# Carrying the cell state to the next step on the Scalar engine instead of the Vector engine, with the semaphores that go with it

A Trainium2 kernel in raw Bass, reviewed for correctness before it was run.

## The reference

~~~python
import numpy as np
import jax
import jax.numpy as jnp
def _softmax(x, axis=-1):
    return jax.nn.softmax(x, axis=axis)
def _gelu(x):
    return jax.nn.gelu(x, approximate=True)
def _silu(x):
    return jax.nn.silu(x)
def _sigmoid(x):
    return jax.nn.sigmoid(x)
def _layernorm(x, axis=-1, eps=1e-05):
    m = jnp.mean(x, axis=axis, keepdims=True)
    v = jnp.var(x, axis=axis, keepdims=True)
    return (x - m) / jnp.sqrt(v + eps)
def _scatter_add(tgt, idx, src, axis=0):
    return tgt.at[idx].add(src)
def _segment_sum(src, seg, n):
    return jax.ops.segment_sum(src, seg, n)
kernel_name = 'mk_cond_resid_d1_seqx_r2_bba3f0'
def setup_inputs(seed: int=0):
    np.random.seed(seed)
    _w = jnp.asarray
    def _rec_inputs():
        import jax
        import jax.numpy as jnp
        _rk = jax.random.key(seed)
        x = -0.000125 + 0.9999 * jax.random.normal(jax.random.fold_in(_rk, 1), (16, 512, 512), jnp.float32)
        _lenS = 512 - jax.random.randint(jax.random.fold_in(_rk, 7), (16,), 0, max(1, 512 // 4) + 1, jnp.int32)
        _lenS2 = 512 - jax.random.randint(jax.random.fold_in(_rk, 8), (16,), 0, max(1, 512 // 4) + 1, jnp.int32)
        cond_1024 = -0.00493535 + 1.00056 * jax.random.normal(jax.random.fold_in(_rk, 11), (16, 512), jnp.float32)
        return (x, cond_1024)
    x, cond_1024 = _rec_inputs()
    def _L0_cond_setup():
        import jax, jax.numpy as jnp
        import numpy as np
        import math
        N, T, D, H = (64, 256, 512, 512)
        key = jax.random.key(seed)
        k1, k2, k3, k4 = jax.random.split(key, 4)
        x = jax.random.normal(k1, (N, T, D), dtype=jnp.float32)
        h0 = jax.random.normal(k2, (N, H), dtype=jnp.float32)
        Wx = jax.random.normal(k3, (D, 4 * H), dtype=jnp.float32) / math.sqrt(D)
        Wh = jax.random.normal(k4, (H, 4 * H), dtype=jnp.float32) / math.sqrt(H)
        b = jnp.zeros((4 * H,), dtype=jnp.float32)
        return {'x': x, 'h0': h0, 'Wx': Wx, 'Wh': Wh, 'b': b}
    _L0_cond_all = _L0_cond_setup()
    _L0_cond_in = {k: v for k, v in _L0_cond_all.items() if k in ('Wx', 'Wh', 'b')}
    del _L0_cond_all
    return {'x': x, 'cond_1024': cond_1024, 'L0_cond_Wx': _L0_cond_in['Wx'], 'L0_cond_Wh': _L0_cond_in['Wh'], 'L0_cond_b': _L0_cond_in['b']}
def reference(x, cond_1024, L0_cond_Wx, L0_cond_Wh, L0_cond_b):
    import jax
    import jax.numpy as jnp
    def _L0_cond_ref(x, h0, Wx, Wh, b):
        import jax, jax.numpy as jnp
        import numpy as np
        import math
        N, T, D, H = (64, 256, 512, 512)
        Hdim = h0.shape[1]
        xW = jnp.einsum('ntd,dg->ntg', x, Wx) + b
        def step(carry, xw_t):
            prev_h, prev_c = carry
            a = xw_t + prev_h @ Wh
            i = jax.nn.sigmoid(a[:, :Hdim])
            f = jax.nn.sigmoid(a[:, Hdim:2 * Hdim])
            o = jax.nn.sigmoid(a[:, 2 * Hdim:3 * Hdim])
            g = jnp.tanh(a[:, 3 * Hdim:])
            next_c = f * prev_c + i * g
            next_h = o * jnp.tanh(next_c)
            return ((next_h, next_c), next_h)
        c0 = jnp.zeros_like(h0)
        _, hs = jax.lax.scan(step, (h0, c0), jnp.swapaxes(xW, 0, 1))
        return jnp.swapaxes(hs, 0, 1)
    x = x + _L0_cond_ref(x, cond_1024, L0_cond_Wx, L0_cond_Wh, L0_cond_b)
    return x
_drawn_inputs = setup_inputs
def setup_inputs(seed=0):
    import zlib
    import numpy as np
    out = dict(_drawn_inputs(seed))
    spreads = {'L0_cond_b': (0.0, 0.1)}
    factors = {}
    for name, (base, spread) in spreads.items():
        noise = np.random.default_rng([zlib.crc32(name.encode()), seed]).standard_normal(out[name].shape)
        drawn = base * np.exp(spread * noise) if base else spread * noise
        out[name] = jnp.asarray(drawn.astype(out[name].dtype))
    for name, factor in factors.items():
        out[name] = (out[name] * factor).astype(out[name].dtype)
    return out
~~~

## The kernel before

This version passed the check below.

~~~python
from contextlib import ExitStack
import concourse.bass as bass
from concourse import mybir
ALU = mybir.AluOpType
ACT = mybir.ActivationFunctionType
AX = mybir.AxisListType
F32 = mybir.dt.float32
F16 = mybir.dt.float16
BF16 = mybir.dt.bfloat16
I32 = mybir.dt.int32
TINY = 2.0 ** -60
H_SCALE = 2.0 ** 13
G, Q, C, B = 4, 4, 4, 16
NG = 2
CHUNK = 16
QUARTER = 4
QUARTERS = CHUNK // QUARTER
PE_LOW = 3
LATE_PAIRS = {0: 4, 5: 5, 6: 6, 9: 7}
GATE_ORDER = (3, 1, 0, 2)
def lstm_kernel(nc, x, h0, wx, wh, bias, out):
    P, T = out.shape[0], out.shape[1]
    F = C * B
    CHUNKS = T // CHUNK
    HALF = CHUNK // 2
    GL = 256
    assert P == 128 and T % CHUNK == 0 and CHUNKS >= 2 and x.shape[1] == T // 2
    with ExitStack() as ctx:
        def sb(name, shape, dt):
            return ctx.enter_context(nc.sbuf_tensor(name, shape, dt))
        def psum(name, shape, dt):
            return ctx.enter_context(nc.psum_tensor(name, shape, dt))
        def sem(name):
            return ctx.enter_context(nc.semaphore(name))
        w32 = {k: sb(f"{k}32", [128, C, NG * Q, GL], F32) for k in ("wx", "wh")}
        w_high = {k: sb(f"{k}_high", [128, C, NG * Q, GL], F16) for k in ("wx", "wh")}
        w_low = {k: sb(f"{k}_low", [128, C, NG * Q, GL], F16) for k in ("wx", "wh")}
        b_rows = sb("b_rows", [128, NG, GL], F32)
        h0_feat = sb("h0_feat", [128, C, B], F32)
        ones = sb("ones", [128, 128], F32)
        ones_16 = sb("ones_16", [128, 128], BF16)
        diagonal = sb("diagonal", [128, 128], I32)
        minus_unit = sb("minus_unit", [128, 128], F16)
        wx_units = [sb(f"wx_unit{k}", [128, 128], F32) for k in range(2)]
        w_tops = sb("w_tops", [128, 2, C], F32)
        tops = sb("tops", [128, 3], F32)
        bounds = sb("bounds", [128, 3], F32)
        exponents = sb("exponents", [128, 3], I32)
        scale_bits = sb("scale_bits", [128, 3], I32)
        inverse_bits = sb("inverse_bits", [128, 3], I32)
        wx_scale, wh_scale, h0_scale = (scale_bits[:, n:n + 1].bitcast(F32) for n in range(3))
        wx_inverse, wh_inverse = (inverse_bits[:, n:n + 1].bitcast(F32) for n in range(2))
        half_scale = sb("half_scale", [128, 2], F32)
        top_scale = sb("top_scale", [128, 1], F32)
        one_gate = sb("one_gate", [128, 1], F32)
        h0_cap = sb("h0_cap", [128, 1], F32)
        factors = sb("factors", [128, 2], F32)
        h0_scaling = sb("h0_scaling", [128, 1], F32)
        step_inverse = sb("step_inverse", [128, 2], F32)
        mask_base = sb("mask_base", [128, 2], F32)
        x_tops = sb("x_tops", [128, QUARTERS + 1], F32)
        x_top = sb("x_top", [128, 1], BF16)
        x_bound = sb("x_bound", [128, 1], F32)
        x_exponent = sb("x_exponent", [128, 1], I32)
        x_scale_bits = sb("x_scale_bits", [128, 1], I32)
        acc_scale = sb("acc_scale", [128, 1], F32)
        acc_inverse = sb("acc_inverse", [128, 1], I32)
        first_inverse = sb("first_inverse", [128, 2], F32)
        scales = [sb(f"scales{i}", [128, 2], F32) for i in range(2)]
        masks = [sb(f"masks{i}", [128, 2], F32) for i in range(2)]
        x_ring = [sb(f"x_ring{i}", [128, CHUNK // 2, 2 * F], F32) for i in range(2)]
        x_halves = sb("x_halves", [128, CHUNK // 2, C, 2, 2 * B], F16)
        step_mask = sb("step_mask", [128, 2], F32)
        out_ring = [sb(f"out_ring{i}", [128, HALF, F], F32) for i in range(2)]
        h_halves = [sb(f"h_halves{i}", [128, C, 3, B], F16) for i in range(2)]
        h_feat = [sb(f"h_feat{i}", [128, C, B], F32) for i in range(2)]
        turned = [sb(f"turned{n}", [128, 8, 2, B], F32) for n in range(NG)]
        o_preact = [sb(f"o_preact{n}", [128, 2, B], F32) for n in range(NG)]
        gates = [[sb(f"gates{p}{n}", [128, 5, 2 * B], F32) for n in range(NG)] for p in range(2)]
        products = [sb(f"products{n}", [128, 2, 2 * B], F32) for n in range(NG)]
        acc = [psum(f"acc{p}", [128, NG, 512], F32) for p in range(2)]
        x_accs = psum("x_accs", [128, 2, NG, GL], F32)
        x_acc = [x_accs[:, i] for i in range(2)]
        mailbox = [psum(f"mailbox{n}", [128, 512], F32) for n in range(NG)]
        preact = [mailbox[n][:, 0:96].rearrange("p (k b) -> p k b", b=B) for n in range(NG)]
        cell = [mailbox[n][:, 128:128 + 2 * B] for n in range(NG)]
        wx_sums = mailbox[0][:, 256:260]
        x_sums = mailbox[1][:, 256:257]
        wh_sums = mailbox[0][:, 260:264]
        spare = mailbox[1][:, 0:512]
        rooms = [acc[p][:].rearrange("p b (q g) -> p b q g", g=GL) for p in range(2)]
        rooms.append(x_accs[:].rearrange("p b n g -> p b n g"))
        room_of = (0, 1, 2, 0, 1, 0)
        room_free = (0, 0, 0, 1, 2, 4)
        cell_tanh = [mailbox[n][:, 480:480 + 2 * B] for n in range(NG)]
        w_loaded = {k: [sem(f"{k}_loaded{c}") for c in range(C)] for k in ("wx", "wh")}
        b_loaded = sem("b_loaded")
        h0_loaded = sem("h0_loaded")
        x_loaded = [sem(f"x_loaded{i}") for i in range(2)]
        out_free = [sem(f"out_free{i}") for i in range(2)]
        ones_ready = sem("ones_ready")
        zeroed = sem("zeroed")
        dve_setup = sem("dve_setup")
        tops_ready = sem("tops_ready")
        sums_ready = sem("sums_ready")
        wx_scale_ready = sem("wx_scale_ready")
        wh_scale_ready = sem("wh_scale_ready")
        wx_high_done = sem("wx_high_done")
        wh_high_done = sem("wh_high_done")
        wx_low_done = sem("wx_low_done")
        wx_last_high = sem("wx_last_high")
        wx_last_low = sem("wx_last_low")
        diagonal_ready = sem("diagonal_ready")
        minus_ready = sem("minus_ready")
        units_ready = sem("units_ready")
        low_placed = sem("low_placed")
        wh_low_done = sem("wh_low_done")
        b_ready = sem("b_ready")
        x_tops_done = sem("x_tops_done")
        x_top_ready = sem("x_top_ready")
        x_sum_ready = sem("x_sum_ready")
        x_scale_ready = sem("x_scale_ready")
        scale_step = sem("scale_step")
        x_high_ready = sem("x_high_ready")
        x_ready = sem("x_ready")
        bias_placed = sem("bias_placed")
        x_summed = sem("x_summed")
        acc_filled = sem("acc_filled")
        mask_cleared = sem("mask_cleared")
        mask_ready = sem("mask_ready")
        acc_ready = sem("acc_ready")
        turned_ready = sem("turned_ready")
        preact_ready = sem("preact_ready")
        gates_ready = sem("gates_ready")
        o_preact_ready = [sem(f"o_preact_ready{n}") for n in range(NG)]
        products_ready = sem("products_ready")
        cell_ready = sem("cell_ready")
        cell_kept = sem("cell_kept")
        h_parts_ready = [sem(f"h_parts_ready{n}") for n in range(NG)]
        h_high_ready = sem("h_high_ready")
        h_feat_ready = sem("h_feat_ready")
        h_ready = sem("h_ready")
        out_ready = sem("out_ready")
        block = ctx.enter_context(nc.Block())
        @block.sync
        def _(sp):
            for c in range(C):
                sp.dma_start(w32["wx"][:, c, 0:Q], wx[:, c, 0:Q]).then_inc(w_loaded["wx"][c], 16)
            sp.dma_start(x_ring[0][:], x[:, 0:CHUNK // 2, :]).then_inc(x_loaded[0], 16)
            for c in range(C):
                sp.dma_start(w32["wh"][:, c, 0:Q], wh[:, c, 0:Q]).then_inc(w_loaded["wh"][c], 16)
            sp.dma_start(x_ring[1][:], x[:, CHUNK // 2:CHUNK, :]).then_inc(x_loaded[1], 16)
            for first in range(0, T, QUARTER):
                chunk, at = divmod(first, CHUNK)
                half, slot = divmod(at, HALF)
                sp.wait_ge(out_ready, first + QUARTER)
                sp.dma_start(out[:, first:first + QUARTER, :], out_ring[half][:, slot:slot + QUARTER]).then_inc(out_free[half], 16)
                if chunk + 2 < CHUNKS:
                    ahead = first // 2 + CHUNK
                    sp.dma_start(x_ring[chunk % 2][:, at // 2:at // 2 + QUARTER // 2], x[:, ahead:ahead + QUARTER // 2, :])\
                        .then_inc(x_loaded[chunk % 2], 16)
            for half in range(2):
                sp.wait_ge(out_free[half], 32 * CHUNKS + 1)
        @block.gpsimd
        def _(pool):
            pool.memset(ones[:], 1.0).then_inc(ones_ready, 1)
            pool.memset(ones_16[:], 1.0).then_inc(ones_ready, 1)
            pool.iota(diagonal[:], [[1, 128]], base=0, channel_multiplier=-1).then_inc(diagonal_ready, 1)
            for p in range(2):
                pool.memset(h_halves[p][:], 0.0).then_inc(zeroed, 1)
                for n in range(NG):
                    pool.memset(gates[p][n][:], 0.0).then_inc(zeroed, 1)
            for half in range(2):
                pool.memset(out_ring[half][:], 0.0).then_inc(out_free[half], 1)
            for parity in range(2):
                pool.memset(step_mask[:, parity:parity + 1], parity).then_inc(mask_cleared, 1)
            pool.wait_ge(mask_cleared, 2)
            for j in range(Q):
                for parity in range(2):
                    pool.memset(step_mask[32 * j:32 * j + B, parity:parity + 1], 1 - parity).then_inc(mask_ready, 1)
            pool.wait_ge(mask_ready, 2 * Q)
            for half in range(2):
                pool.wait_ge(out_free[half], 1)
            pool.wait_ge(units_ready, 2)
            for cols, scale in ((slice(0, 64), scale_bits[:, 0:1].bitcast(F32)), (slice(64, GL), half_scale[:, 0:1])):
                pool.tensor_scalar(w_high["wx"][:, C - 1, :, cols], w32["wx"][:, C - 1, :, cols], scale, None, ALU.mult)\
                    .then_inc(wx_last_high, 1)
            for t in range(T):
                pool.wait_ge(turned_ready, NG * t + 1)
                pool.tensor_tensor(o_preact[0][:], turned[0][:, 6:8, 0, :], turned[0][:, 6:8, 1, :], ALU.add)\
                    .then_inc(o_preact_ready[0], 1)
        @block.scalar
        def _(act):
            for c in range(C):
                act.dma_start(w32["wx"][:, c, Q:], wx[:, c, Q:]).then_inc(w_loaded["wx"][c], 16)
            act.dma_start(h0_feat[:], h0).then_inc(h0_loaded, 16)
            for c in range(C):
                act.dma_start(w32["wh"][:, c, Q:], wh[:, c, Q:]).then_inc(w_loaded["wh"][c], 16)
            act.dma_start(b_rows[:], bias).then_inc(b_loaded, 16)
            act.wait_ge(ones_ready, 2)
            act.activation(one_gate[:], ones[:, 0:1], ACT.Sigmoid)
            def high_of_w(k, n, c, done):
                act.activation(w_high[k][:, c, :, 0:64], w32[k][:, c, :, 0:64], ACT.Copy, scale=scale_bits[:, n:n + 1].bitcast(F32))
                act.activation(w_high[k][:, c, :, 64:GL], w32[k][:, c, :, 64:GL], ACT.Copy, scale=half_scale[:, n:n + 1])\
                    .then_inc(done, 1)
            def high_of_x(chunk, q):
                two = slice(QUARTER // 2 * q, QUARTER // 2 * (q + 1))
                act.activation(x_halves[:, two, :, 0, :], x_ring[chunk % 2][:, two, :].rearrange("p t (c b) -> p t c b", b=2 * B),
                               ACT.Copy, scale=scales[chunk % 2][:, 0:1]).then_inc(x_high_ready, 1)
            first_rescale = [act.alloc_register(f"first_rescale{k}") for k in range(2)]
            rescale = [act.alloc_register(f"rescale{k}") for k in range(2)]
            b_scale = [act.alloc_register(f"b_scale{p}") for p in range(2)]
            def place_bias(pair):
                act.activation(x_acc[pair % 2], b_rows[:], ACT.Copy, scale=b_scale[2 * pair // CHUNK % 2]).then_inc(bias_placed, 1)
            def fill(t):
                mask = masks[t // CHUNK % 2] if t > 0 else step_mask
                act.activation(acc[t % 2][:, :, 0:GL], x_acc[t // 2 % 2], ACT.Copy, scale=mask[:, t % 2:t % 2 + 1])\
                    .then_inc(acc_filled, 1)
            def take_low(k):
                c, n = divmod(k, NG)
                act.wait_ge(low_placed, k + 1)
                act.activation(w_low["wx"][:, c, n * Q:(n + 1) * Q].rearrange("p (b q) g -> p b q g", q=2), rooms[room_of[k]], ACT.Copy)\
                    .then_inc(wx_low_done, 1)
            act.wait_ge(wx_scale_ready, 1)
            high_of_w("wx", 0, 0, wx_high_done)
            high_of_w("wx", 0, 1, wx_high_done)
            take_low(0)
            high_of_w("wx", 0, 2, wx_high_done)
            take_low(1)
            take_low(2)
            take_low(3)
            act.wait_ge(b_loaded, 16)
            act.activation(b_rows[:, :, 64:GL], b_rows[:, :, 64:GL], ACT.Copy, scale=0.5).then_inc(b_ready, 1)
            act.wait_ge(wh_scale_ready, 1)
            high_of_w("wh", 1, 0, wh_high_done)
            take_low(4)
            act.wait_ge(x_loaded[0], 16)
            act.wait_ge(x_scale_ready, 1)
            high_of_x(0, 0)
            act.wait_ge(zeroed, 6)
            act.activation(h_halves[1][:, :, 1, :], h0_feat[:], ACT.Copy, scale=h0_scaling[:]).then_inc(h_high_ready, NG)
            for k in range(2):
                act.reg_load(first_rescale[k], first_inverse[0:1, k:k + 1].bitcast(I32))
                act.reg_load(rescale[k], step_inverse[0:1, k:k + 1].bitcast(I32))
            act.reg_load(b_scale[0], scales[0][0:1, 1:2].bitcast(I32))
            take_low(5)
            act.wait_ge(b_ready, 1)
            act.wait_ge(wx_low_done, 3)
            place_bias(0)
            high_of_w("wh", 1, 1, wh_high_done)
            high_of_w("wh", 1, 2, wh_high_done)
            act.wait_ge(mask_ready, 2 * Q)
            act.wait_ge(x_summed, 1)
            act.wait_ge(wx_low_done, 2 * PE_LOW)
            fill(0)
            high_of_w("wh", 1, 3, wh_high_done)
            place_bias(1)
            high_of_x(0, 1)
            for t in range(T):
                par = t % 2
                chunk, at = divmod(t, CHUNK)
                if t % 2 == 1 and t + 3 < T:
                    act.wait_ge(acc_filled, t + 1)
                    place_bias((t + 3) // 2)
                if t + 1 < T:
                    if t % 2 == 1:
                        act.wait_ge(x_summed, (t + 1) // 2 + 1)
                    fill(t + 1)
                def three_gates(n):
                    act.wait_ge(preact_ready, NG * t + n + 1)
                    act.activation(gates[par][n][:, 1:4, :], preact[n].rearrange("p (g c) b -> p g (c b)", c=2), ACT.Tanh,
                                   scale=(rescale if t > 0 else first_rescale)[0]).then_inc(gates_ready, 1)
                def last_gate(n):
                    act.wait_ge(o_preact_ready[n], t + 1)
                    act.activation(gates[par][n][:, 4, :], o_preact[n][:].rearrange("p c b -> p (c b)"), ACT.Sigmoid,
                                   scale=(rescale if t > 0 else first_rescale)[1]).then_inc(h_parts_ready[n], 1)
                def tanh_of_cell(n):
                    act.wait_ge(cell_ready, NG * t + n + 1)
                    act.activation(cell_tanh[n], cell[n], ACT.Tanh, scale=0.5)\
                        .then_inc(h_parts_ready[n], 1)
                three_gates(0)
                last_gate(0)
                three_gates(1)
                tanh_of_cell(0)
                last_gate(1)
                tanh_of_cell(1)
                if chunk == 0 and at in (0, 1):
                    high_of_x(chunk, at + 2)
                if at in (12, 13, 14, 15) and chunk + 1 < CHUNKS:
                    if at == 12:
                        act.wait_ge(x_scale_ready, chunk + 2)
                        act.reg_load(b_scale[(chunk + 1) % 2], scales[(chunk + 1) % 2][0:1, 1:2].bitcast(I32))
                        act.wait_ge(x_loaded[(chunk + 1) % 2], 16 + 16 * QUARTERS * ((chunk + 1) // 2))
                    high_of_x(chunk + 1, at - 12)
        @block.tensor
        def _(pe):
            def keep_busy(times):
                for _ in range(times):
                    pe.matmul(spare[:, 0:128], ones_16[:], ones_16[:], start=True, stop=True, skip_group_check=True)
            pe.wait_ge(ones_ready, 2)
            pe.wait_ge(w_loaded["wx"][2], 32)
            keep_busy(38)
            pe.wait_ge(tops_ready, 1)
            pe.matmul(wx_sums[:, 0:1], ones[:], tops[:, 0:1], start=True, stop=True).then_inc(sums_ready, 1)
            keep_busy(10)
            def place_low(k):
                c, n = divmod(k, NG)
                room = rooms[room_of[k]]
                if room_free[k] > 0:
                    pe.wait_ge(wx_low_done, room_free[k])
                for unit, cols in enumerate((slice(0, 64), slice(64, GL))):
                    for b in range(2):
                        q = n * Q + 2 * b
                        pe.matmul(room[:, b, :, cols], wx_units[unit][:], w32["wx"][:, c, q:q + 2, cols], start=unit == 0, stop=False,
                                  skip_group_check=True)
                pe.wait_ge(wx_high_done, c + 1)
                for b in range(2):
                    q = n * Q + 2 * b
                    last = pe.matmul(room[:, b], minus_unit[:], w_high["wx"][:, c, q:q + 2], start=False, stop=True, skip_group_check=True)
                last.then_inc(low_placed, 1)
            pe.wait_ge(minus_ready, 1)
            pe.wait_ge(units_ready, 2)
            for k in range(3):
                place_low(k)
            pe.wait_ge(x_top_ready, 1)
            pe.matmul(x_sums, ones_16[:], x_top[:], start=True, stop=True).then_inc(x_sum_ready, 1)
            place_low(3)
            pe.wait_ge(tops_ready, 2)
            pe.matmul(wh_sums[:, 1:3], ones[:], tops[:, 1:3], start=True, stop=True).then_inc(sums_ready, 1)
            for k in range(4, 2 * PE_LOW):
                place_low(k)
            def input_part(pair, of):
                for c in of:
                    for half, w in ((0, w_high["wx"]), (1, w_high["wx"]), (0, w_low["wx"])):
                        for j in range(Q):
                            last = pe.matmul(x_acc[pair % 2][32 * j:32 * j + 32], x_halves[:, pair % (CHUNK // 2), c, half],
                                             w[:, c].rearrange("p (n q) g -> p q n g", q=Q)[:, j],
                                             start=False, stop=False, skip_group_check=True)
                return last
            def recurrent_low(par, n, of):
                for c in of:
                    for j in range(Q):
                        pe.matmul(acc[par][32 * j:32 * j + 32, n, 0:GL], h_halves[1 - par][:, c, 0:2], w_low["wh"][:, c, n * Q + j],
                                  start=False, stop=False, skip_group_check=True)
            def recurrent_high(par, n, of):
                for c in of:
                    for j in range(Q):
                        last = pe.matmul(acc[par][32 * j:32 * j + 32, n, 0:GL], h_halves[1 - par][:, c, 1:3], w_high["wh"][:, c, n * Q + j],
                                         start=False, stop=c == C - 1, skip_group_check=True)
                return last
            pe.wait_ge(scale_step, 1)
            keep_busy(12)
            pe.wait_ge(zeroed, 6)
            pe.wait_ge(x_ready, 1)
            pe.wait_ge(bias_placed, 1)
            pe.wait_ge(wx_low_done, 4)
            input_part(0, (0, 1))
            pe.wait_ge(wx_last_low, 1)
            input_part(0, (3,))
            pe.wait_ge(wx_low_done, 2 * PE_LOW)
            input_part(0, (2,)).then_inc(x_summed, 1)
            pe.wait_ge(acc_filled, 1)
            pe.wait_ge(h_ready, 3)
            for c in range(C):
                if c == C - 1:
                    pe.wait_ge(bias_placed, 2)
                    input_part(1, (0, 1))
                pe.wait_ge(wh_low_done, c + 1)
                recurrent_low(0, 0, (c,))
                first = recurrent_high(0, 0, (c,))
                recurrent_low(0, 1, (c,))
                second = recurrent_high(0, 1, (c,))
                if c == C - 1:
                    first.then_inc(acc_ready, 1)
                    second.then_inc(acc_ready, 1)
            for t in range(T):
                par = t % 2
                chunk, at = divmod(t, CHUNK)
                if t > 0:
                    pe.wait_ge(h_high_ready, NG * t + 1)
                    recurrent_low(par, 0, (0, 1))
                    recurrent_low(par, 1, (0, 1))
                    pe.wait_ge(h_ready, 3 * t + 1)
                    recurrent_high(par, 0, (0, 1))
                    pe.wait_ge(h_high_ready, NG * t + 2)
                    recurrent_low(par, 0, (2, 3))
                    pe.wait_ge(h_ready, 3 * t + 2)
                    recurrent_high(par, 0, (2,))
                    pe.wait_ge(h_ready, 3 * t + 3)
                    recurrent_high(par, 0, (3,)).then_inc(acc_ready, 1)
                    recurrent_high(par, 1, (0, 1))
                    recurrent_low(par, 1, (2, 3))
                    recurrent_high(par, 1, (2, 3)).then_inc(acc_ready, 1)
                if at == 6 and chunk + 1 < CHUNKS:
                    pe.wait_ge(x_top_ready, chunk + 2)
                    pe.matmul(x_sums, ones_16[:], x_top[:], start=True, stop=True).then_inc(x_sum_ready, 1)
                if t + 1 < T:
                    pair = (t + 3) // 2
                    if 2 * pair >= T:
                        pe.wait_ge(acc_filled, t + 2)
                    elif t % 2 == 1:
                        if t == 1:
                            pe.wait_ge(x_ready, 2)
                        if at == 13:
                            pe.wait_ge(x_ready, QUARTERS + CHUNK // 2 * chunk + 1)
                        pe.wait_ge(bias_placed, pair + 1)
                        input_part(pair, (0,))
                        pe.wait_ge(acc_filled, t + 2)
                        input_part(pair, (1,))
                    else:
                        input_part(pair, (2,))
                        pe.wait_ge(acc_filled, t + 2)
                        input_part(pair, (3,)).then_inc(x_summed, 1)
        @block.vector
        def _(dve):
            count = [0]
            def then(ins):
                count[0] += 1
                ins.then_inc(dve_setup, 1)
                dve.wait_ge(dve_setup, count[0])
            def search_w(k, n, c):
                dve.wait_ge(w_loaded[k][c], 32)
                dve.tensor_reduce(w_tops[:, n, c:c + 1], w32[k][:, c], AX.XY, ALU.max, apply_absolute_value=True)\
                    .then_inc(dve_setup, 1)
                count[0] += 1
            def scale_of(sums, a, b):
                then(dve.tensor_scalar(bounds[:, a:b], sums[:, a:b], TINY, None, ALU.max))
                then(dve.tensor_scalar(exponents[:, a:b], bounds[:, a:b].bitcast(I32), 0x7F800000, None, ALU.bitwise_and))
                dve.tensor_scalar(scale_bits[:, a:b], exponents[:, a:b], -1.0, float((127 + 14 + 127) << 23), ALU.mult, ALU.add)
                then(dve.tensor_scalar(inverse_bits[:, a:b], exponents[:, a:b], float(-(14 << 23)), None, ALU.add))
            def low_of_w(k, n, c, done):
                dve.scalar_tensor_tensor(w_low[k][:, c, :, 0:64], w32[k][:, c, :, 0:64], scale_bits[:, n:n + 1].bitcast(F32),
                                         w_high[k][:, c, :, 0:64], ALU.mult, ALU.subtract)
                dve.scalar_tensor_tensor(w_low[k][:, c, :, 64:GL], w32[k][:, c, :, 64:GL], half_scale[:, n:n + 1],
                                         w_high[k][:, c, :, 64:GL], ALU.mult, ALU.subtract).then_inc(done, 1)
            dve.wait_ge(diagonal_ready, 1)
            dve.tensor_scalar(minus_unit[:], diagonal[:], 0.0, -1.0, ALU.is_equal, ALU.mult).then_inc(minus_ready, 1)
            for c in range(C):
                search_w("wx", 0, c)
            dve.wait_ge(dve_setup, count[0])
            dve.tensor_reduce(tops[:, 0:1], w_tops[:, 0], AX.X, ALU.max).then_inc(tops_ready, 1)
            dve.wait_ge(x_loaded[0], 16)
            dve.tensor_reduce(x_tops[:, 0:1], x_ring[0][:, 0:CHUNK // 4], AX.XY, ALU.max, apply_absolute_value=True)\
                .then_inc(x_tops_done, 1)
            dve.wait_ge(sums_ready, 1)
            scale_of(wx_sums, 0, 1)
            dve.tensor_scalar(half_scale[:, 0:1], wx_scale, 0.5, None, ALU.mult).then_inc(wx_scale_ready, 1)
            dve.tensor_scalar(wx_units[0][:], diagonal[:], 0.0, wx_scale, ALU.is_equal, ALU.mult).then_inc(units_ready, 1)
            dve.wait_ge(wx_scale_ready, 1)
            dve.tensor_scalar(wx_units[1][:], diagonal[:], 0.0, half_scale[:, 0:1], ALU.is_equal, ALU.mult).then_inc(units_ready, 1)
            dve.tensor_reduce(x_tops[:, 1:2], x_ring[0][:, CHUNK // 4:], AX.XY, ALU.max, apply_absolute_value=True)\
                .then_inc(x_tops_done, 1)
            dve.wait_ge(h0_loaded, 16)
            then(dve.tensor_reduce(tops[:, 2:3], h0_feat[:], AX.XY, ALU.max, apply_absolute_value=True))
            dve.wait_ge(x_tops_done, 2)
            dve.tensor_reduce(x_top[:], x_tops[:, 0:2], AX.X, ALU.max).then_inc(x_top_ready, 1)
            for c in range(C):
                search_w("wh", 1, c)
            dve.wait_ge(dve_setup, count[0])
            dve.tensor_reduce(tops[:, 1:2], w_tops[:, 1], AX.X, ALU.max).then_inc(tops_ready, 1)
            def x_bound_of():
                dve.tensor_scalar(x_bound[:], x_sums, TINY, None, ALU.max).then_inc(scale_step, 1)
            def x_exponent_of(top):
                dve.tensor_scalar(x_exponent[:], top.bitcast(I32), 0x7F800000, None, ALU.bitwise_and).then_inc(scale_step, 1)
            def x_scale_of():
                dve.tensor_scalar(x_scale_bits[:], x_exponent[:], -1.0, float((127 + 14 + 127) << 23), ALU.mult, ALU.add)\
                    .then_inc(scale_step, 1)
            def acc_scale_of():
                dve.tensor_scalar(acc_scale[:], x_scale_bits[:].bitcast(F32), wx_scale, top_scale[:], ALU.mult, ALU.min)\
                    .then_inc(scale_step, 1)
            def scales_of(par):
                dve.tensor_scalar(scales[par][:], factors[:], acc_scale[:], None, ALU.mult).then_inc(scale_step, 1)
            def acc_inverse_of():
                dve.tensor_scalar(acc_inverse[:], acc_scale[:].bitcast(I32), -1.0, float(254 << 23), ALU.mult, ALU.add)\
                    .then_inc(scale_step, 1)
            def masks_of(par):
                dve.tensor_scalar(masks[par][:], mask_base[:], acc_inverse[:].bitcast(F32), None, ALU.mult).then_inc(x_scale_ready, 1)
            dve.wait_ge(x_sum_ready, 1)
            x_bound_of()
            dve.wait_ge(scale_step, 1)
            x_exponent_of(x_bound[:])
            dve.memset(x_tops[:, QUARTERS:], TINY / 128).then_inc(x_tops_done, 1)
            dve.wait_ge(scale_step, 2)
            x_scale_of()
            dve.tensor_copy(factors[:, 0:1], wx_inverse)
            dve.memset(factors[:, 1:2], 1.0)
            dve.wait_ge(sums_ready, 2)
            scale_of(wh_sums, 1, 3)
            dve.tensor_scalar(half_scale[:, 1:2], wh_scale, 0.5, None, ALU.mult).then_inc(wh_scale_ready, 1)
            dve.tensor_scalar(top_scale[:], wh_scale, H_SCALE, None, ALU.mult)
            dve.tensor_scalar(h0_cap[:], wh_scale, h0_scale, None, ALU.mult)
            dve.tensor_scalar(step_inverse[:, 0:1], wh_inverse, 1 / H_SCALE, None, ALU.mult)
            dve.tensor_scalar(step_inverse[:, 1:2], wh_inverse, 2 / H_SCALE, None, ALU.mult)
            dve.wait_ge(mask_ready, 2 * Q)
            then(dve.tensor_scalar(mask_base[:], step_mask[:], wh_scale, H_SCALE, ALU.mult, ALU.mult))
            dve.wait_ge(scale_step, 3)
            acc_scale_of()
            dve.wait_ge(scale_step, 4)
            then(dve.tensor_scalar(acc_scale[:], acc_scale[:], h0_cap[:], None, ALU.min))
            scales_of(0)
            acc_inverse_of()
            then(dve.tensor_scalar(h0_scaling[:], acc_scale[:], wh_inverse, None, ALU.mult))
            dve.wait_ge(scale_step, 6)
            dve.tensor_copy(first_inverse[:, 0:1], acc_inverse[:].bitcast(F32))
            then(dve.tensor_scalar(first_inverse[:, 1:2], acc_inverse[:].bitcast(F32), 2.0, None, ALU.mult))
            masks_of(0)
            dve.wait_ge(wx_last_high, 2)
            low_of_w("wx", 0, C - 1, wx_last_low)
            dve.wait_ge(h_high_ready, NG)
            dve.scalar_tensor_tensor(h_halves[1][:, :, 2, :], h0_feat[:], h0_scaling[:], h_halves[1][:, :, 1, :],
                                     ALU.mult, ALU.subtract).then_inc(h_ready, 3)
            def low_of_x(chunk, q):
                two = slice(QUARTER // 2 * q, QUARTER // 2 * (q + 1))
                halves = x_halves[:, two].rearrange("p t c s b -> p (t c) s b")
                dve.wait_ge(x_high_ready, QUARTERS * chunk + q + 1)
                dve.scalar_tensor_tensor(halves[:, :, 1, :], x_ring[chunk % 2][:, two, :].rearrange("p t (c b) -> p (t c) b", b=2 * B),
                                         scales[chunk % 2][:, 0:1], halves[:, :, 0, :], ALU.mult, ALU.subtract).then_inc(x_ready, 1)
            def low_of_x_pair(chunk, pair):
                halves = x_halves[:, pair]
                dve.wait_ge(x_high_ready, QUARTERS * chunk + pair // 2 + 1)
                dve.scalar_tensor_tensor(halves[:, :, 1, :], x_ring[chunk % 2][:, pair, :].rearrange("p (c b) -> p c b", b=2 * B),
                                         scales[chunk % 2][:, 0:1], halves[:, :, 0, :], ALU.mult, ALU.subtract).then_inc(x_ready, 1)
            low_of_x(0, 0)
            for c in range(C):
                dve.wait_ge(wh_high_done, c + 1)
                low_of_w("wh", 1, c, wh_low_done)
            for t in range(T):
                par = t % 2
                chunk, at = divmod(t, CHUNK)
                later = (chunk + 1) % 2
                nth = [NG * t + n + 1 for n in range(NG)]
                def turn(n):
                    dve.wait_ge(acc_ready, nth[n])
                    dve.transpose(turned[n][:].rearrange("p g s b -> p (g s b)"), acc[par][:, n, 0:GL]).then_inc(turned_ready, 1)
                def add_three(n):
                    dve.wait_ge(turned_ready, nth[n])
                    dve.tensor_tensor(preact[n], turned[n][:, 0:6, 0, :], turned[n][:, 0:6, 1, :], ALU.add)\
                        .then_inc(preact_ready, 1)
                def add_last(n):
                    dve.tensor_tensor(o_preact[n][:], turned[n][:, 6:8, 0, :], turned[n][:, 6:8, 1, :], ALU.add)\
                        .then_inc(o_preact_ready[n], 1)
                def gate_products(n):
                    dve.wait_ge(gates_ready, nth[n])
                    dve.scalar_tensor_tensor(products[n][:], gates[par][n][:, 2:4, :], 1.0, gates[par][n][:, 0:2, :],
                                             ALU.add, ALU.mult).then_inc(products_ready, 1)
                def new_cell(n):
                    dve.wait_ge(products_ready, nth[n])
                    dve.scalar_tensor_tensor(cell[n], products[n][:, 0, :], 0.5, products[n][:, 1, :],
                                             ALU.mult, ALU.add).then_inc(cell_ready, 1)
                def keep_cell(n):
                    dve.scalar_tensor_tensor(gates[1 - par][n][:, 0, :], products[n][:, 0, :], 0.5, products[n][:, 1, :],
                                             ALU.mult, ALU.add).then_inc(cell_kept, 1)
                def high_of_h(n):
                    og, ct = (k.rearrange("p (c b) -> p c b", b=B) for k in (gates[par][n][:, 4, :], cell_tanh[n]))
                    dve.wait_ge(h_parts_ready[n], 2 * (t + 1))
                    dve.scalar_tensor_tensor(h_halves[par][:, 2 * n:2 * n + 2, 1, :], og, H_SCALE, ct, ALU.mult, ALU.mult)\
                        .then_inc(h_high_ready, 1)
                def full_h(n):
                    og, ct = (k.rearrange("p (c b) -> p c b", b=B) for k in (gates[par][n][:, 4, :], cell_tanh[n]))
                    dve.scalar_tensor_tensor(h_feat[par][:, 2 * n:2 * n + 2, :], og, H_SCALE, ct, ALU.mult, ALU.mult)\
                        .then_inc(h_feat_ready, 1)
                def low_of_h(first, blocks, kept):
                    cs = slice(first, first + blocks)
                    dve.wait_ge(h_feat_ready, NG * t + kept)
                    dve.tensor_tensor(h_halves[par][:, cs, 2, :], h_feat[par][:, cs, :], h_halves[par][:, cs, 1, :], ALU.subtract)\
                        .then_inc(h_ready, 1)
                turn(0)
                add_three(0)
                turn(1)
                gate_products(0)
                if at == 6 and chunk + 1 < CHUNKS:
                    dve.wait_ge(x_sum_ready, chunk + 2)
                add_three(1)
                new_cell(0)
                add_last(1)
                gate_products(1)
                high_of_h(0)
                new_cell(1)
                full_h(0)
                keep_cell(0)
                low_of_h(0, 2, 1)
                high_of_h(1)
                full_h(1)
                keep_cell(1)
                low_of_h(2, 1, 2)
                low_of_h(3, 1, 2)
                dve.wait_ge(cell_kept, NG * (t + 1))
                half, slot = divmod(at, HALF)
                if slot == 0:
                    dve.wait_ge(out_free[half], 32 * chunk + 1)
                x_now = x_ring[chunk % 2][:, at // 2, :].rearrange("p (c s b) -> p c s b", s=2, b=B)[:, :, at % 2, :]
                dve.scalar_tensor_tensor(out_ring[half][:, slot, :].rearrange("p (c b) -> p c b", b=B), h_feat[par][:],
                                         1 / H_SCALE, x_now, ALU.mult, ALU.add).then_inc(out_ready, 1)
                if chunk == 0 and at in (0, 1, 2):
                    low_of_x(chunk, at + 1)
                if chunk > 0 and at in LATE_PAIRS:
                    low_of_x_pair(chunk, LATE_PAIRS[at])
                if chunk + 1 == CHUNKS:
                    continue
                if at in (1, 2, 3, 4):
                    if at == 1:
                        dve.wait_ge(x_loaded[later], 16 + 16 * QUARTERS * ((chunk + 1) // 2))
                    q = at - 1
                    dve.tensor_reduce(x_tops[:, q:q + 1], x_ring[later][:, QUARTER // 2 * q:QUARTER // 2 * (q + 1), :], AX.XY, ALU.max,
                                      apply_absolute_value=True).then_inc(x_tops_done, 1)
                elif at == 5:
                    dve.wait_ge(x_tops_done, QUARTERS * (chunk + 1) + 3)
                    dve.tensor_reduce(x_top[:], x_tops[:], AX.X, ALU.max).then_inc(x_top_ready, 1)
                elif at == 6:
                    x_exponent_of(x_sums)
                elif at == 7:
                    dve.wait_ge(scale_step, 5 * chunk + 7)
                    x_scale_of()
                elif at == 8:
                    dve.wait_ge(scale_step, 5 * chunk + 8)
                    acc_scale_of()
                elif at == 10:
                    dve.wait_ge(scale_step, 5 * chunk + 9)
                    scales_of(later)
                    acc_inverse_of()
                elif at == 11:
                    dve.wait_ge(scale_step, 5 * chunk + 11)
                    masks_of(later)
                elif at in (12, 13, 14, 15):
                    low_of_x_pair(chunk + 1, at - 12)
def kernel(**inputs):
    import numpy as np
    from concourse import bacc
    from concourse.bass_utils import run_bass_kernel_spmd
    nc = bacc.Bacc("TRN2", target_bir_lowering=False, num_devices=1)
    x = np.asarray(inputs["x"])
    T = x.shape[1]
    def features_first(a):
        return a.reshape(B, -1, Q, C, 32).transpose(2, 4, 1, 3, 0).reshape(128, -1, C * B)
    def weight_tiles(w):
        w = w.reshape(Q, C, 32, G, Q, NG, 2, 32)[:, :, :, GATE_ORDER]
        return w.transpose(0, 2, 1, 5, 4, 3, 6, 7).reshape(128, C, NG * Q, 256)
    def bias_rows(b):
        rows = b.reshape(G, Q, NG, 2, 32)[list(GATE_ORDER)].transpose(1, 2, 0, 3, 4).reshape(Q, 1, NG, 256)
        return rows.repeat(2 * B, axis=1).reshape(128, NG, 256)
    laid = {
        "x": features_first(x).reshape(128, T // 2, 2, C, B).transpose(0, 1, 3, 2, 4).reshape(128, T // 2, 2 * C * B),
        "h0": features_first(np.asarray(inputs["cond_1024"])[:, None]).reshape(128, C, B),
        "wx": weight_tiles(np.asarray(inputs["L0_cond_Wx"])),
        "wh": weight_tiles(np.asarray(inputs["L0_cond_Wh"])),
        "b": bias_rows(np.asarray(inputs["L0_cond_b"])),
    }
    arrays, args = {}, []
    for name, a in laid.items():
        a = np.ascontiguousarray(a)
        arrays[f"in_{name}"] = a
        args.append(nc.dram_tensor(f"in_{name}", a.shape, mybir.dt.from_np(a.dtype), kind="ExternalInput").ap())
    args.append(nc.dram_tensor("out_0", (128, T, C * B), F32, kind="ExternalOutput").ap())
    lstm_kernel(nc, *args)
    r = run_bass_kernel_spmd(nc, [arrays], core_ids=[0])
    y = np.asarray(r.results[0]["out_0"])
    return np.ascontiguousarray(y.reshape(Q, 32, T, C, B).transpose(4, 2, 0, 3, 1).reshape(B, T, Q * C * 32))
~~~

## The change

The Vector engine is the busiest engine in each LSTM step, and it computed the new cell state twice: once into PSUM for the tanh and once into the SBUF gate buffer for the next step. The change drops the second computation. The Scalar engine instead copies `cell[n]` from PSUM into `gates[1 - par][n][:, 0, :]` after its tanh work. `cell_kept` is split per half so that the next write of each mailbox bank, and the PE's `x_sums` matmul, wait only for the copy that concerns them.

~~~diff
--- before.py
+++ after.py
@@ -134,9 +134,9 @@
         gates_ready = sem("gates_ready")
         o_preact_ready = [sem(f"o_preact_ready{n}") for n in range(NG)]
         products_ready = sem("products_ready")
         cell_ready = sem("cell_ready")
-        cell_kept = sem("cell_kept")
+        cell_kept = [sem(f"cell_kept{n}") for n in range(NG)]
         h_parts_ready = [sem(f"h_parts_ready{n}") for n in range(NG)]
         h_high_ready = sem("h_high_ready")
         h_feat_ready = sem("h_feat_ready")
         h_ready = sem("h_ready")
@@ -277,14 +277,21 @@
                 def tanh_of_cell(n):
                     act.wait_ge(cell_ready, NG * t + n + 1)
                     act.activation(cell_tanh[n], cell[n], ACT.Tanh, scale=0.5)\
                         .then_inc(h_parts_ready[n], 1)
+                def keep_cell(n):
+                    act.wait_ge(h_feat_ready, NG * t + n + 1)
+                    act.activation(gates[1 - par][n][:, 0, :], cell[n], ACT.Copy).then_inc(cell_kept[n], 1)
                 three_gates(0)
                 last_gate(0)
                 three_gates(1)
                 tanh_of_cell(0)
                 last_gate(1)
                 tanh_of_cell(1)
+                keep_cell(0)
+                if at == 6 and chunk + 1 < CHUNKS:
+                    act.wait_ge(scale_step, 5 * chunk + 7)
+                keep_cell(1)
                 if chunk == 0 and at in (0, 1):
                     high_of_x(chunk, at + 2)
                 if at in (12, 13, 14, 15) and chunk + 1 < CHUNKS:
                     if at == 12:
@@ -392,8 +399,9 @@
                     recurrent_low(par, 1, (2, 3))
                     recurrent_high(par, 1, (2, 3)).then_inc(acc_ready, 1)
                 if at == 6 and chunk + 1 < CHUNKS:
                     pe.wait_ge(x_top_ready, chunk + 2)
+                    pe.wait_ge(cell_kept[1], t)
                     pe.matmul(x_sums, ones_16[:], x_top[:], start=True, stop=True).then_inc(x_sum_ready, 1)
                 if t + 1 < T:
                     pair = (t + 3) // 2
                     if 2 * pair >= T:
@@ -533,8 +541,10 @@
                     dve.wait_ge(acc_ready, nth[n])
                     dve.transpose(turned[n][:].rearrange("p g s b -> p (g s b)"), acc[par][:, n, 0:GL]).then_inc(turned_ready, 1)
                 def add_three(n):
                     dve.wait_ge(turned_ready, nth[n])
+                    if t > 0:
+                        dve.wait_ge(cell_kept[n], t)
                     dve.tensor_tensor(preact[n], turned[n][:, 0:6, 0, :], turned[n][:, 0:6, 1, :], ALU.add)\
                         .then_inc(preact_ready, 1)
                 def add_last(n):
                     dve.tensor_tensor(o_preact[n][:], turned[n][:, 6:8, 0, :], turned[n][:, 6:8, 1, :], ALU.add)\
@@ -546,11 +556,8 @@
                 def new_cell(n):
                     dve.wait_ge(products_ready, nth[n])
                     dve.scalar_tensor_tensor(cell[n], products[n][:, 0, :], 0.5, products[n][:, 1, :],
                                              ALU.mult, ALU.add).then_inc(cell_ready, 1)
-                def keep_cell(n):
-                    dve.scalar_tensor_tensor(gates[1 - par][n][:, 0, :], products[n][:, 0, :], 0.5, products[n][:, 1, :],
-                                             ALU.mult, ALU.add).then_inc(cell_kept, 1)
                 def high_of_h(n):
                     og, ct = (k.rearrange("p (c b) -> p c b", b=B) for k in (gates[par][n][:, 4, :], cell_tanh[n]))
                     dve.wait_ge(h_parts_ready[n], 2 * (t + 1))
                     dve.scalar_tensor_tensor(h_halves[par][:, 2 * n:2 * n + 2, 1, :], og, H_SCALE, ct, ALU.mult, ALU.mult)\
@@ -576,16 +583,13 @@
                 gate_products(1)
                 high_of_h(0)
                 new_cell(1)
                 full_h(0)
-                keep_cell(0)
                 low_of_h(0, 2, 1)
                 high_of_h(1)
                 full_h(1)
-                keep_cell(1)
                 low_of_h(2, 1, 2)
                 low_of_h(3, 1, 2)
-                dve.wait_ge(cell_kept, NG * (t + 1))
                 half, slot = divmod(at, HALF)
                 if slot == 0:
                     dve.wait_ge(out_free[half], 32 * chunk + 1)
                 x_now = x_ring[chunk % 2][:, at // 2, :].rearrange("p (c s b) -> p c s b", s=2, b=B)[:, :, at % 2, :]
~~~

## The check

The check is the build for the chip, then a run in the instruction-level simulator with its race detector on. The run must end, and the outputs must be finite and agree with the reference within bounds. The ways it can end:

A. it passes
B. a data race: two accesses to the same memory (SBUF, PSUM or DRAM) that nothing orders, a PSUM bank conflict among them
C. a semaphore race: a wait that different increments can meet, or an increment or clear that is not ordered with a wait and can change what the wait sees
D. deadlock or hang: instructions wait on each other for ever, whether the build finds the cycle, the simulator stops, or the run times out
E. NaN or inf turns up in an output or on the way
F. wrong values: finite, but they differ from the reference by more than the check allows
G. a read of memory that was never written or still holds another tile's data, or an access out of bounds
H. the build refuses the kernel: no space, an operand or instruction that the hardware rules do not allow, or a check of the builder such as low-precision accumulation
I. the chip stops the program with an error

## The review, before the run

The new access is a ScalarE read of `mailbox[n]` (one 2 KiB PSUM bank each) late in the step. The Trainium skill's PSUM page says any two engines on the same bank and quadrant collide, reads included. So every neighbour of that read in the bank needs an edge.

**Mailbox bank, before the copy.**
- DVE's last mailbox reads in step t are `high_of_h(n)` and `full_h(n)`, both of `cell_tanh[n]`.
- `act.wait_ge(h_feat_ready, NG * t + n + 1)` is met only by `full_h(n)` of step t: two increments per step, n=0 first. `high_of_h(n)` and `new_cell(n)` precede it on DVE.
- `keep_cell(0)` may overlap `high_of_h(1)`, but these use different banks.

**Mailbox bank, after the copy.**
- DVE's next access is `add_three(n)` of the next step. It waits `cell_kept[n] >= t`, and steps 0..t-1 give exactly t increments.
- `turn(n)` runs earlier but reads `acc`, which is in other banks.
- `new_cell(n)` overwrites `cell[n]` only after that wait.

**Bank 1 at `at == 6`** is the place deserving least trust, because a third engine enters.
- PE writes `x_sums` after `pe.wait_ge(cell_kept[1], t)`, so the copy of step t-1 is done.
- DVE waits `x_sum_ready` before `add_three(1)`, as before.
- DVE reads `x_sums` again at the end of the step in `x_exponent_of`, possibly beside `keep_cell(1)`. ACT waits `scale_step >= 5 * chunk + 7` first.
- Setup leaves `scale_step` at 6 (bound, exponent, scale, acc scale, scales, inverse). Each chunk adds 5, and the exponent op is the first of them. So 5·chunk+7 is exactly that op.
- The last chunk skips the matmul, the exponent op and the ACT wait under the same condition.

**Deadlock.**
- At `at == 6` ACT waits for the end of DVE's step. DVE needs from ACT only the copies of step t-1 (`cell_kept[n]`), gates and tanh, issued before this step's copies, and `x_high_ready` for late pair 6, issued in the previous chunk.
- PE waits on ACT's step t-1, whose `keep_cell(1)` needs only `full_h(1)` of t-1. PE signalled `acc_ready` for t-1 earlier.
- ACT's later start delays `fill(t + 1)` and `place_bias`. PE waits for these only after issuing its own `acc_ready`, so no cycle closes.
- `low_of_x(0, q)` needs `high_of_x` from the preceding ACT step or from setup. The copies precede it and need only DVE work that comes earlier.

**Gate buffer slot 0.**
- Written by ACT at t in `gates[1 - par]` and read by `gate_products(n)` at t+1. DVE has passed `cell_kept[n]` in `add_three(n)` by then.
- The previous reader is `gate_products(n)` of t-1, long before the `full_h(n)` of t that ACT waits for.
- The Pool zeroing is covered by ACT's `wait_ge(zeroed, 6)`. Step 0 still reads the zeroed `gates[0]`.

**The removed DVE wait on `cell_kept`.**
- It protected the same-engine read of the kept cell, which DVE no longer writes.
- The output op reads `h_feat[par]`. `low_of_h(2, 1, 2)` already waits `h_feat_ready >= NG*t+2`.
- `products[n]` is now last read by `new_cell(n)`, whose completion returns to DVE through `cell_ready` and `h_parts_ready`.

**Semaphores.** `cell_kept[n]` is raised only by ACT, in order. `scale_step` and `h_feat_ready` are raised only by DVE. One extra semaphore leaves the total far below 256, the count on the core, of which some are reserved.

**Shapes and legality.** `cell[n]` and the slot are both [128, 32] fp32, and ScalarE may read PSUM. `ACT.Copy` without a scale is already used in `take_low`. The closure reads `par` within its own step.

**Numerics.** The old op evaluated the same expression on the same `products` as `new_cell`. A fp32 copy carries the same value, and all 128 partitions of `cell[n]` are written each step.

**Written bits.** The `x_sums` matmul with `start=True` clears bank bits only after the old cell was copied. The new cell is written afterwards by DVE, and the tanh already read it that way.

Chances: A 93%, B 3%, C 1%, D 1%, E 0.3%, F 0.8%, G 0.3%, H 0.5%, I 0.1%.
Forecast: A

## The result

The version passed the check. It also gave the right result on a Trainium2 chip.

## An earlier try

An earlier version of this change failed with a data race:

~~~text
PsumBankConflict: PSUM bank conflict (core 0): Activation READ(mailbox0) and the earlier DVE READ(mailbox0) both use PSUM bank 6, partitions 0-31, and nothing orders them: the earlier instruction is DVE instruction #69 and engine Activation is only synchronized with DVE instructions through #68. Two engines may not access one 2048-byte PSUM bank within the same 32-partition quadrant at the same time, reads included and whether or not their bytes overlap (here partitions 0-127 on DVE and 0-127 on Activation): the bank is one single-ported RAM per partition and the hardware does not arbitrate. On trn2 the NEFF runs to completion and NRT reports TRAINIUM_NC_ERROR_TYPE_PSUM_COLLISION (NRT_EXEC_COMPLETED_WITH_ERR, code 1004), a colliding read can return corrupted data and a colliding Activation or DVE write is mostly dropped; measured for every pairing of a PE write, an Activation read or write and a DVE read or write in one block, clean across quadrants and across banks. Order the two with a semaphore wait, or put them on different banks. (neuron-cc's scheduler fences such pairs, in a pass concourse does not run; Tile serializes the accesses to each PSUM bank.)
[cut]
~~~

From that version to this one:

~~~diff
--- before.py
+++ after.py
@@ -279,6 +279,7 @@
                     act.activation(cell_tanh[n], cell[n], ACT.Tanh, scale=0.5)\
                         .then_inc(h_parts_ready[n], 1)
                 def keep_cell(n):
+                    act.wait_ge(h_feat_ready, NG * t + n + 1)
                     act.activation(gates[1 - par][n][:, 0, :], cell[n], ACT.Copy).then_inc(cell_kept[n], 1)
                 three_gates(0)
                 last_gate(0)
@@ -287,6 +288,8 @@
                 last_gate(1)
                 tanh_of_cell(1)
                 keep_cell(0)
+                if at == 6 and chunk + 1 < CHUNKS:
+                    act.wait_ge(scale_step, 5 * chunk + 7)
                 keep_cell(1)
                 if chunk == 0 and at in (0, 1):
                     high_of_x(chunk, at + 2)
@@ -397,6 +400,7 @@
                     recurrent_high(par, 1, (2, 3)).then_inc(acc_ready, 1)
                 if at == 6 and chunk + 1 < CHUNKS:
                     pe.wait_ge(x_top_ready, chunk + 2)
+                    pe.wait_ge(cell_kept[1], t)
                     pe.matmul(x_sums, ones_16[:], x_top[:], start=True, stop=True).then_inc(x_sum_ready, 1)
                 if t + 1 < T:
                     pair = (t + 3) // 2
@@ -538,6 +542,8 @@
                     dve.transpose(turned[n][:].rearrange("p g s b -> p (g s b)"), acc[par][:, n, 0:GL]).then_inc(turned_ready, 1)
                 def add_three(n):
                     dve.wait_ge(turned_ready, nth[n])
+                    if t > 0:
+                        dve.wait_ge(cell_kept[n], t)
                     dve.tensor_tensor(preact[n], turned[n][:, 0:6, 0, :], turned[n][:, 0:6, 1, :], ALU.add)\
                         .then_inc(preact_ready, 1)
                 def add_last(n):
@@ -545,8 +551,6 @@
                         .then_inc(o_preact_ready[n], 1)
                 def gate_products(n):
                     dve.wait_ge(gates_ready, nth[n])
-                    if t > 0:
-                        dve.wait_ge(cell_kept[n], t)
                     dve.scalar_tensor_tensor(products[n][:], gates[par][n][:, 2:4, :], 1.0, gates[par][n][:, 0:2, :],
                                              ALU.add, ALU.mult).then_inc(products_ready, 1)
                 def new_cell(n):
~~~

## Which parts matter

Each of these was run through the same check:

- the change without its part at lines 287 to 396 (from `if chunk == 0 and at in (0, 1):`) of the kernel before: deadlocked ("DeadlockException: Deadlock detected! / simulate(): machine quiescent with 67 timeline(s) still parked — deadlock: /   core 0 I-1576: parked on SemWait { wait: SyncWait { sync_type: semaphore, id: 146, ant_name: Some("preact_ready"), wait_mode: sem_ge_imm, wait_value: Some(3), wait_reg: None }, receive_overhead_ns: 8 }")

## Why

The change adds an Activation read of each mailbox bank late in the step. Per the Trainium skill's PSUM page, two engines in one bank and quadrant collide, even two readers on different columns. So the change holds only if every neighbour of `act.activation(gates[1 - par][n][:, 0, :], cell[n], ACT.Copy)` in that bank is ordered.

**Before the copy: DVE's reads of `cell_tanh[n]`.** This is the place the earlier try decides. It had no `act.wait_ge(h_feat_ready, NG * t + n + 1)`. The last DVE instruction ACT knew of then was `new_cell(1)`, through the `cell_ready` wait in `tanh_of_cell(1)`.

Counting DVE instructions without waits gives 58 before the step loop. In trip 0, `new_cell(1)` is number 68 and `full_h(0)` is number 69. The message says ACT is synchronized through #68 and clashes with #69 on `mailbox0`. So the pair was `keep_cell(0)` against `full_h(0)`, two reads on different columns.

`full_h` raises `h_feat_ready` twice per step, n=0 first, so the value `NG * t + n + 1` is reached exactly by `full_h(n)` of step t. `high_of_h(n)` is earlier on DVE and is covered too. Waiting on `cell_ready` alone was the small slip.

**After the copy: DVE's next write.** `add_three(n)` writes `preact[n]` in the same bank. `dve.wait_ge(cell_kept[n], t)` stands before it, and steps 0 to t-1 give t increments. The earlier try had this wait in `gate_products`, which comes after `add_three` in code order. In most steps the write of `add_three(0)` then had no edge from the copy: `fill(t + 1)`, which the PE needs, is issued before the copies. The write of `add_three(1)` came after the `gates_ready` wait in `gate_products(0)`, which ACT meets only after the copies of the step before. That second gap is read from the code. The earlier run stopped at the other pair, so this gap alone was not run.

**Bank of `mailbox[1]` at `at == 6`.**
- The PE writes `x_sums` there. `pe.wait_ge(cell_kept[1], t)` puts the write after the copy of step t-1. Neither `x_top_ready` nor `acc_filled` implies that.
- DVE reads `x_sums` in `x_exponent_of` at the end of the step, after `full_h(1)`, so the `h_feat_ready` wait does not cover it. `act.wait_ge(scale_step, 5 * chunk + 7)` does. Setup makes six increments and each chunk five, the first being the exponent op.
- Dropping either wait by itself was not run.

**No cycle.** At `at == 6` ACT waits near the end of DVE's step. Everything DVE needs from ACT up to there precedes this step's copies: the gates, the tanh, the copies of step t-1 and, for the late pair, `high_of_x` from the previous chunk. `fill(t + 1)` was issued at the start of the step.

**The run with a part left out.** Line 287 is where the `keep_cell` calls go in and line 396 is where the PE wait goes in, so both were absent. A wait for `preact_ready` at 3 is `three_gates(0)` in trip 1 (2·1+0+1), ACT's first wait on DVE in that trip. Behind that value stands DVE's `add_three(0)` of trip 1. Its `cell_kept[0]` wait for 1 comes before its increment, and nothing raises `cell_kept[0]`. DVE's park is inferred, since the printed text shows only the ACT wait. This run shows that the increments are needed. It does not test the PE wait or ACT's `scale_step` wait, which was absent too.

**Values.** The removed op used the same expression and `products` as `new_cell`. The copy carries the fp32 result from PSUM, and the passing run agrees.

## On a chip

The PSUM page says that reads near the edge of a collision window can come back wrong even without an error, so a chip run that ends without an error would not by itself show that nothing collided. Here the chip run gave the right result, and the ordering rests on semaphore waits in the code.

## The review in hindsight

The review was right, and the deciding step was its opening: "So every neighbour of that read in the bank needs an edge." It treated read against read on different columns as a conflict and closed the edge before the copy with "is met only by `full_h(n)` of step t". That is the edge whose absence made the earlier try fail. It also found the third engine at `at == 6` and counted `scale_step` to 5·chunk+7, where a wait one too low would have let `keep_cell(1)` overlap `x_exponent_of`. It checked that the `cell_kept` wait stands at `add_three`, the first DVE access to the bank in the next step. Its semaphore total, "far below 256", was stated without a count, but nothing hung on it.

## What to carry to other kernels

When work that touches PSUM moves from one engine to another, list every access to that bank by any engine before and after it, reads and unrelated columns included, and find the wait for each. A wait that protects the data handed on can come too late: check that the order holds, directly or through other waits, before the other engine's first access to the bank, not just before the first use of the value. When a semaphore gains a new waiter, check that the calls that raise it are present in every trip, or the next step can park.
